# A change to a kernel

A Trainium2 kernel in Tile. Each change is traced through the code before it is run; then its result is given, and at the end why.

## The inputs

The reference program's inputs, by name, type and shape:

~~~text
L0_attn_X: float32 [4, 512, 512]
L0_attn_ln_w: float32 [512]
L0_attn_ln_b: float32 [512]
L0_attn_W_in: float32 [512, 1536]
L0_attn_W_out: float32 [512, 512]
L0_ffn_gate_w: float32 [512, 64]
L0_ffn_bias: float32 [64]
L0_ffn_w_gate: float32 [64, 512, 192]
L0_ffn_w_up: float32 [64, 512, 192]
L0_ffn_w_down: float32 [64, 192, 512]
L0_ffn_ws_gate: float32 [512, 192]
L0_ffn_ws_up: float32 [512, 192]
L0_ffn_ws_down: float32 [192, 512]
~~~

## The kernel

This version passes the check below. Parts that the changes do not touch are left out, as marked.

~~~python
import math
from contextlib import ExitStack
import concourse.bass as bass
import concourse.tile as tile
from concourse import mybir
from concourse.masks import make_identity
from concourse._compat import with_exitstack
F32 = mybir.dt.float32
BF = mybir.dt.bfloat16
U32 = mybir.dt.uint32
I32 = mybir.dt.int32
AF = mybir.ActivationFunctionType
ALU = mybir.AluOpType
AX = mybir.AxisListType
P = 128
B, S, D = 4, 512, 512
T = B * S
NT = T // P
TPB = S // P
DC = D // P
H, DH = 16, 32
HG = P // DH
NC = H // HG
ROT = DH // 2
E, K, F = 64, 6, 192
G, KG = 8, 4
EG = E // G
FH = F // 2
CAP = 96
NEG, BIG = -3.0e38, 3.0e38
EPS = 1e-5
SA, SB = 12, 8
XW = D + E
WS, WX = 2, 3
FC = F - P
GA = 6
W_SCALE = 0.25 * 2.5
class Pieces:
    def __init__(self):
        self.left, self.deferred, self.later = [], [], []
    def add(self, pieces):
        self.left.extend(pieces)
    def take(self):
        if self.left:
            self.left.pop(0)[1]()
    def short(self):
        if self.left and self.left[0][0] < 1.0:
            self.take()
    def long(self, keep=0):
        if sum(p[0] >= 1.0 for p in self.left) > keep:
            self.short()
            self.take()
    def flush(self, n=0):
        todo, self.deferred = self.deferred + self.later[:n], []
        del self.later[:n]
        for go in todo:
            go()
    def all(self):
        while self.left:
            self.take()
            self.flush()
        self.flush(len(self.later))
@with_exitstack
def macaron_kernel(ctx: ExitStack, tc: tile.TileContext, X, ln_w, ln_b, W_in, W_out, gate_w, bias,
                   w_gate, w_up, w_down, ws_gate, ws_up, ws_down, rope, out):
    nc = tc.nc
    X = X.flatten_outer_dims()
    out = out.flatten_outer_dims()
    const = ctx.enter_context(tc.tile_pool(name="const", bufs=1))
    small = ctx.enter_context(tc.tile_pool(name="small", bufs=4))
    xp = ctx.enter_context(tc.tile_pool(name="xp", bufs=B))
    late = ctx.enter_context(tc.tile_pool(name="late", bufs=1))
    wp = ctx.enter_context(tc.tile_pool(name="wp", bufs=WS))
    dram = ctx.enter_context(tc.tile_pool(name="dram", bufs=1, space=bass.MemoryType.DRAM))
    gw = const.tile([P, DC, E], F32, name="gw")
    nc.scalar.dma_start(gw, gate_w.rearrange("(p c) e -> p c e", c=DC))
    bias_h = const.tile([P, E], F32, name="bias_h")
    nc.scalar.dma_start(bias_h, bias.partition_broadcast(P))
    nc.gpsimd.tensor_scalar(bias_h, bias_h, 0.5, None, ALU.add)
    wsgu = const.tile([P, 2, DC, F], F32, name="wsgu")
    wsd = const.tile([FH, 2, D], F32, name="wsd")
    lnw_b = const.tile([P, D], F32, name="lnw_b")
    lnb_b = const.tile([P, D], F32, name="lnb_b")
    rope_sb = const.tile([P, TPB, 2 * ROT], F32, name="rope_sb")
    ident = const.tile([P, P], F32, name="ident")
    make_identity(nc, ident)
    ones = const.tile([P, P], BF, name="ones")
    nc.gpsimd.memset(ones, 1.0)
    before = const.tile([P, P], BF, name="before")
    nc.gpsimd.affine_select(out=before, in_=ones, compare_op=ALU.is_gt, fill=0.0, base=0,
                            pattern=[[1, P]], channel_multiplier=-1)
    ones8 = const.tile([P, G, G], F32, name="ones8")
    nc.gpsimd.memset(ones8, 1.0)
    lower = const.tile([P, G, G], F32, name="lower")
    nc.gpsimd.affine_select(out=lower, in_=ones8, compare_op=ALU.is_gt, fill=0.0, base=0,
                            pattern=[[1, G], [-1, G]], channel_multiplier=0)
    digit_a = const.tile([P, SA, EG], BF, name="digit_a")
    nc.gpsimd.iota(digit_a, pattern=[[1, SA], [0, EG]], base=1, channel_multiplier=0,
                   allow_small_or_imprecise_dtypes=True)
    digit_b = const.tile([P, SB, EG], BF, name="digit_b")
    nc.gpsimd.iota(digit_b, pattern=[[1, SB], [0, EG]], base=0, channel_multiplier=0,
                   allow_small_or_imprecise_dtypes=True)
    part_1 = const.tile([P, 1], F32, name="part_1")
    nc.gpsimd.iota(part_1, pattern=[[0, 1]], base=1, channel_multiplier=1, allow_small_or_imprecise_dtypes=True)
    part_2 = const.tile([P, 1], F32, name="part_2")
    nc.gpsimd.iota(part_2, pattern=[[0, 1]], base=1 + P, channel_multiplier=1, allow_small_or_imprecise_dtypes=True)
    dump = const.tile([P, 1], F32, name="dump")
    nc.gpsimd.iota(dump, pattern=[[0, 1]], base=T + 1, channel_multiplier=1, allow_small_or_imprecise_dtypes=True)
    same = const.tile([CAP, EG], BF, name="same")
    sel = const.tile([CAP, SB, SA, SB], BF, name="sel")
    pick = const.tile([P, NC, P], F32, name="pick")
    with tc.tile_pool(name="once", bufs=1) as once:
        pick1 = once.tile([P, NC, P], F32, name="pick1")
# ... lines 114 to 119 left out
        eyes = once.tile([CAP, EG, SA], BF, name="eyes")
# ... lines 121 to 124 left out
        band = once.tile([CAP, SA], BF, name="band")
# ... lines 126 to 129 left out
    zero = const.tile([P, XW], F32, name="zero")
    nc.gpsimd.memset(zero, 0.0)
    def row_stats(rows, mv=None):
        mv = small.tile([P, len(rows), 2], F32, tag=f"mv{len(rows)}", name="mv") if mv is None else mv
        for i, r in enumerate(rows):
            st = small.tile([P, 6], F32, tag="st", name="st")
            nc.vector.bn_stats(st, r)
            nc.vector.bn_aggr(mv[:, i, :], st)
        return mv
    def rsqrt(v, n):
        c, rs = (small.tile([P, n], F32, tag=f"{t}{n}", name=t) for t in ("c", "rs"))
        half = small.tile([P, n], I32, tag=f"half{n}", name="half")
        nc.vector.tensor_single_scalar(half, v.bitcast(I32), 1, ALU.arith_shift_right)
        nc.vector.tensor_scalar(rs.bitcast(I32), half, -1.0, float(0x5f3759df), ALU.mult, ALU.add)
        for k in range(3):
            nc.vector.scalar_tensor_tensor(c, rs, -0.5, rs, ALU.mult, ALU.mult)
            nc.vector.tensor_mul(c, c, v)
            nc.vector.scalar_tensor_tensor(rs, c, 1.5, rs, ALU.add, ALU.mult)
            if k == 0:
                yield
        return rs
    def norm_stats(mv, n):
        v = small.tile([P, n], F32, tag=f"v{n}", name="v")
        nc.vector.tensor_scalar(v, mv[:, :, 1], EPS, None, ALU.add)
        return (yield from rsqrt(v, n))
    def both_stats(mv, n):
        v = small.tile([P, 2, n], F32, tag=f"vv{n}", name="vv")
        nc.vector.tensor_scalar(v[:, 0], mv[:, :, 1], EPS, None, ALU.add)
        nc.vector.tensor_scalar(v[:, 1], mv[:, :, 1], 1.0 + EPS, EPS * EPS, ALU.mult, ALU.add)
        return (yield from rsqrt(v.rearrange("p w n -> p (w n)"), 2 * n))
    def transposed(dst, src, n, w, rows, pool, copy):
        ps = pool.tile([P, 512], F32, tag="ps", name="ps_t")
        view = ps[:w, :n * rows].rearrange("p (c r) -> p c r", c=n)
        for c in range(n):
            nc.tensor.transpose(view[:, c, :], src[:, c * w:(c + 1) * w], ident[:rows, :rows])
        return copy(dst, view)
    def gate_up(bT, weights, rows, psum, pool, bufs):
        gu = psum.tile([P, 512], F32, tag="ps", name="gu")
        for c in range(DC):
            nc.tensor.matmul(gu[:rows, :2 * F].rearrange("p (w f) -> p w f", w=2),
                             lhsT=bT[:, c, :], rhs=weights[:, :, c, :], start=c == 0, stop=c == DC - 1)
        sg, h = pool(bufs)
        nc.scalar.activation(sg[:rows], gu[:rows, 0:F], AF.Tanh, scale=0.5)
        def products():
            nc.vector.scalar_tensor_tensor(sg[:rows], sg[:rows], 1.0, gu[:rows, 0:F], ALU.add, ALU.mult)
            nc.vector.tensor_mul(h[:rows], sg[:rows], gu[:rows, F:2 * F])
            return h
        return products
    xn_d = [dram.tile([T + P, XW], F32, tag=f"xn_d{i}", name=f"xn_d{i}") for i in range(2)]
    total = [[dram.tile([T + P, D], F32, tag=f"total{i}{j}", name=f"total{i}{j}") if (i, j) != (1, 0) else out
              for j in range(2)] for i in range(2)]
    def clear(layer, tiles):
        done = [nc.sync.dma_start(total[layer][1][t * P:(t + 1) * P, :], zero[:, :D]).ins for t in tiles]
        if NT in tiles:
            done.append(nc.sync.dma_start(xn_d[layer][T:T + P, :], zero).ins)
            if layer == 0:
                done.append(nc.sync.dma_start(total[layer][0][T:T + P, :], zero[:, :D]).ins)
                done += [nc.sync.dma_start(total[layer][0][t * P:(t + 1) * P, :], zero[:, :D]).ins
                         for t in range(NT - TPB, NT)]
        return done
    SENT = mybir.DependencyInfo(mybir.DependencyClass.Sync, mybir.DependencyReason.DATA)
    loaded = {}
    def load_pair(layer, n, extra):
        slot = (extra if (n + (0 if layer else WS)) % (WS + WX) >= WS else wp).tile([P, 4608], F32, tag="w", name="w")
        wg = slot[:, 0:2 * DC * F].rearrange("p (t c f) -> p t c f", t=2, c=DC)
        wu = slot[:, 2 * DC * F:4 * DC * F].rearrange("p (t c f) -> p t c f", t=2, c=DC)
        wd = slot[:, 4 * DC * F:].rearrange("p (k d) -> p k d", k=3)
        two = slice(2 * n, 2 * n + 2)
        loaded[layer, n] = (wg, wu, wd)
        return [lambda: nc.sync.dma_start(wg, w_gate[two].rearrange("t (p c) f -> p t c f", c=DC)),
                lambda: nc.sync.dma_start(wu, w_up[two].rearrange("t (p c) f -> p t c f", c=DC)),
                lambda: nc.sync.dma_start(wd, w_down[two].rearrange("t f d -> (t f) d").rearrange("(k p) d -> p k d", p=P))]
    def load_now(*args):
        for go in load_pair(*args):
            go()
    class Route:
        def __init__(self, layer):
            self.layer = layer
            self.before_g = const.tile([P, E], BF, tag=f"before{layer}", name="before_g")
            nc.vector.memset(self.before_g, 0.0)
            self.acc = const.tile([CAP, G, 2 * SB, EG], BF, tag="acc", name="acc") if layer else None
            self.en = const.tile([CAP, E], U32, tag="en", name="en")
            self.stats, self.xn, self.xT, self.lgs, self.h, self.hT = {}, {}, {}, {}, {}, {}
            self.M, self.Ms, self.AV, self.late = {}, {}, {}, []
        def use(self, rp, psT, psM, xn_bufs, dig_bufs=1, last=False, held=None):
            self.rp, self.psT, self.psM, self.last = rp, psT, psM, last
            self.xn_bufs, self.dig_bufs, self.xp = xn_bufs, dig_bufs, (late, TPB)
            self.sums = held and [held.tile([P, 512], F32, tag="ps", name="o") for _ in range(2)]
            for o in self.sums or []:
                nc.tensor.matmul(o[:CAP], lhsT=zero.bitcast(BF)[:, :CAP], rhs=zero.bitcast(BF)[:, :512], start=True, stop=False)
        def begin(self, g, xs, tiles=range(TPB)):
            for _ in self.ready(g, row_stats([xs[i] for i in tiles]), tiles):
                pass
        def ready(self, g, mv, tiles=range(TPB)):
            n = len(tiles)
            rs = yield from norm_stats(mv, n)
            off = small.tile([P, n], F32, tag=f"off{n}", name="off")
            self.begun = nc.vector.scalar_tensor_tensor(off, mv[:, :, 0], -1.0, rs, ALU.mult, ALU.mult).ins
            for k, i in enumerate(tiles):
                self.stats[g, i] = rs[:, k:k + 1], off[:, k:k + 1]
        def row(self, g, xs, i):
            t = g * TPB + i
            xn = self.rp.tile([P, D], F32, tag="xn", name="xn", bufs=self.xn_bufs)
            rs, off = self.stats.pop((g, i))
            nc.scalar.activation(xn.rearrange("p (c q) -> p q c", c=DC), xs[i].rearrange("p (q c) -> p q c", c=DC),
                                 AF.Identity, scale=rs, bias=off)
            nc.sync.dma_start(xn_d[self.layer][t * P:(t + 1) * P, 0:D], xn)
            self.xn[g, i] = xn
        def turn(self, g, i):
            xT = self.xp[0].tile([P, DC, P], F32, tag="xT", name="xT", bufs=self.xp[1])
            transposed(xT, self.xn.pop((g, i)), DC, P, P, self.psT, nc.scalar.copy)
            self.xT[g, i] = xT
        def score(self, g, i):
            lg = self.psM.tile([P, 512], F32, tag="ps", name="lg")
            for c in range(DC):
                nc.tensor.matmul(lg[:, :E], lhsT=self.xT[g, i][:, c, :], rhs=gw[:, c, :],
                                 start=c == 0, stop=c == DC - 1)
            if g not in self.lgs:
                self.lgs[g] = self.rp.tile([P, TPB, E], F32, tag="lgs", name="lgs")
            nc.scalar.activation(self.lgs[g][:, i, :], lg[:, :E], AF.Tanh, scale=0.5)
        def choose(self, g):
            for _ in self.choices(g):
                pass
        def choices(self, g):
            rp, tanhs = self.rp, self.lgs[g]
            sb = rp.tile([P, TPB, E], F32, tag="sb", name="sb", bufs=1)
# ... lines 256 to 258 left out
            m1 = rp.tile([P, TPB * G, 4], F32, tag="m1", name="m1", bufs=1)
            m2 = rp.tile([P, TPB * G, 4], F32, tag="m2", name="m2", bufs=1)
            mt = rp.tile([P, TPB * G, 2], F32, tag="mt", name="mt", bufs=1)
# ... lines 262 to 269 left out
            grp = rp.tile([P, TPB, G], F32, tag="grp", name="grp")
# ... lines 271 to 273 left out
            gt = rp.tile([P, TPB, G, G], F32, tag="gt", name="gt", bufs=1)
            eq = rp.tile([P, TPB, G, G], F32, tag="eq", name="eq", bufs=1)
            nc.vector.tensor_tensor(gt, other, own, ALU.is_gt)
            nc.vector.tensor_tensor(eq, other, own, ALU.is_equal)
            eqv = eq.rearrange("p t g j -> p t (g j)")
            nc.vector.tensor_tensor(
                eqv, eqv, lower.rearrange("p g j -> p (g j)").unsqueeze(1).to_broadcast([P, TPB, G * G]),
                ALU.mult)
            yield
            nc.vector.tensor_add(gt, gt, eq)
            rank = rp.tile([P, TPB, G], F32, tag="rank", name="rank")
            nc.vector.tensor_reduce(rank, gt, AX.X, ALU.add)
            inn = rp.tile([P, TPB * G], F32, tag="inn", name="inn")
            off = rp.tile([P, TPB * G], F32, tag="off", name="off")
            rankf = rank.rearrange("p t g -> p (t g)")
            nc.vector.tensor_scalar(inn, rankf, float(KG), None, ALU.is_lt)
            nc.vector.tensor_scalar(off, rankf, float(KG), NEG, ALU.is_ge, ALU.mult)
            yield
            nc.vector.tensor_tensor(gs, gs, inn.unsqueeze(2).to_broadcast([P, TPB * G, EG]), ALU.mult)
            sx = rp.tile([P, TPB, E + 8 - K], F32, tag="gt", name="sx", bufs=1)
# ... lines 294 to 299 left out
            top = rp.tile([P, TPB, 8], F32, tag="top", name="top")
# ... lines 301 to 303 left out
            sy = rp.tile([P, TPB, E + 8 - K], F32, tag="eq", name="sy", bufs=1)
# ... lines 305 to 307 left out
            M = rp.tile([P, TPB, E], BF, tag="M", name="M", bufs=2 - self.layer)
            nc.vector.tensor_tensor(M, sx[:, :, :E], sy[:, :, :E], ALU.not_equal)
            Ms = rp.tile([P, TPB, E], BF, tag="Ms", name="Ms", bufs=2 - self.layer)
# ... lines 311 to 317 left out
            wt = rp.tile([P, TPB, E], F32, tag="sb", name="wt", bufs=1)
            nc.vector.scalar_tensor_tensor(wt, tanhs, 1.0, M, ALU.add, ALU.mult)
            den = rp.tile([P, TPB], F32, tag="den", name="den")
            nc.vector.tensor_reduce(den, wt, AX.X, ALU.add)
            nc.vector.reciprocal(den, den)
            nc.vector.tensor_scalar(den, den, W_SCALE, None, ALU.mult)
            nc.vector.tensor_tensor(wt, wt, den.unsqueeze(2).to_broadcast([P, TPB, E]), ALU.mult)
            self.late.append((xn_d[self.layer][g * S:(g + 1) * S, D:XW].rearrange("(t p) e -> p t e", p=P), wt))
        def count(self, g):
            rp, M, Ms = self.rp, self.M.pop(g), self.Ms.pop(g)
            pp = self.psM.tile([P, 512], F32, tag="ps", name="pp")
            n = TPB * E
            nc.tensor.matmul(pp[:, :n], lhsT=before, rhs=M.rearrange("p t e -> p (t e)"), start=True, stop=False)
            nc.tensor.matmul(pp[:, :n], lhsT=ones, rhs=Ms.rearrange("p t e -> p (t e)"), start=False, stop=True)
            ppv = pp[:, :n].rearrange("p (t e) -> p t e", t=TPB)
            q = rp.tile([P, TPB, E], I32, tag="eq", name="q", bufs=1)
            nc.vector.tensor_copy(q, ppv)
            nc.vector.tensor_single_scalar(q, q, SB.bit_length() - 1, ALU.arith_shift_right)
            lo = rp.tile([P, TPB, E], BF, tag="lo", name="lo", bufs=1)
            nc.vector.scalar_tensor_tensor(lo, q, -float(SB), ppv, ALU.mult, ALU.add)
            nc.vector.scalar_tensor_tensor(M, ppv, float(CAP), M, ALU.is_lt, ALU.mult)
            hv = rp.tile([P, TPB, E], BF, tag="hv", name="hv", bufs=1)
            nc.vector.scalar_tensor_tensor(hv, q, 1.0, M, ALU.add, ALU.mult)
            self.hv, self.lo = hv, lo
        def digits(self, g, i):
            rp, n = self.rp, 2
            hi, lo = [t[:, i:i + n, :].rearrange("p t (g e) -> p (t g) e", g=G) for t in (self.hv, self.lo)]
            V = rp.tile([P, n * G, 2, SB * EG], BF, tag="V", name="V", bufs=self.dig_bufs)
            nc.vector.tensor_tensor(V[:, :, 1, :].rearrange("p t (b e) -> p t b e", b=SB),
                                    lo.unsqueeze(2).to_broadcast([P, n * G, SB, EG]),
                                    digit_b.unsqueeze(1).to_broadcast([P, n * G, SB, EG]), ALU.is_equal)
            A = rp.tile([P, n * G, SA, EG], BF, tag="A", name="A", bufs=self.dig_bufs)
            nc.vector.tensor_tensor(A, hi.unsqueeze(2).to_broadcast([P, n * G, SA, EG]),
                                    digit_a.unsqueeze(1).to_broadcast([P, n * G, SA, EG]), ALU.is_equal)
            self.AV[g, i] = A, V
        def tokens(self, g, i):
            V = self.AV[g, i][1]
            for j, part in enumerate((part_1, part_2)):
                r = slice(j * G, (j + 1) * G)
                nc.scalar.activation(V[:, r, 0, :], V[:, r, 1, :], AF.Copy, scale=part)
            if self.sums:
                nc.scalar.activation(V[:, :, 1, :], V[:, :, 1, :], AF.Copy, scale=float((g * TPB + i) // 2))
        def spread(self, g, i, psum=None):
            (A, V), n, h = self.AV.pop((g, i)), 2, G // 2
            pair, pairs = (g * TPB + i) // n, NT // n
            for k in range(2):
                o = self.sums[k] if self.sums else (psum or self.psM).tile([P, 512], F32, tag="ps", name="o")
                ov = o[:CAP].rearrange("p (g w e) -> p g w e", g=h, e=EG)
                for q in range(h):
                    for j in range(n):
                        r = j * G + k * h + q
                        nc.tensor.matmul(ov[:, q].rearrange("p w e -> p (w e)"),
                                         lhsT=A[:, r].rearrange("p a e -> p (a e)"),
                                         rhs=V[:, r].rearrange("p w b -> p (w b)"),
                                         start=j == 0 and not self.sums,
                                         stop=j == n - 1 and (not self.sums or (pair, q) == (pairs - 1, h - 1)))
                if self.sums:
                    continue
                to = self.acc[:, k * h:(k + 1) * h]
                index_o, which_o = ov[:, :, :SB], ov[:, :, SB:]
                index, which = to[:, :, :SB], to[:, :, SB:]
                if pair == 0:
                    nc.vector.tensor_copy(index, index_o)
                    nc.vector.memset(which, 0.0)
                else:
                    nc.vector.tensor_tensor(index, index_o, index, ALU.add)
                    nc.vector.scalar_tensor_tensor(which, which_o, float(pair), which, ALU.mult, ALU.add)
        def finish(self, psum=None):
            Z = self.rp.tile([CAP, 2, SB, G, EG], BF, tag="Z", name="Z", bufs=1)
            parts = [(0, self.acc)] if not self.sums else [
                (k * (G // 2), o[:CAP].rearrange("p (g w e) -> p g w e", g=G // 2, e=EG)) for k, o in enumerate(self.sums)]
            for at, part in parts:
                n = part.shape[1]
                nc.vector.tensor_tensor(Z.rearrange("p v b g e -> p (v b) g e")[:, :, at:at + n, :],
                                        part.rearrange("p g w e -> p w g e"),
                                        same.unsqueeze(1).unsqueeze(1).to_broadcast([CAP, 2 * SB, n, EG]), ALU.mult)
            ps = (psum or self.psM).tile([P, 512], F32, tag="ps", name="slots")
            for b in range(SB):
                nc.tensor.matmul(ps[:CAP, :2 * E].rearrange("p (v e) -> p v e", v=2),
                                 lhsT=sel[:, b].rearrange("p a b -> p (a b)"),
                                 rhs=Z[:, :, b].rearrange("p v g e -> p v (g e)"), start=b == 0, stop=b == SB - 1)
            pt = self.rp.tile([CAP, 2, E], F32, tag="pt", name="pt", bufs=1)
            nc.vector.tensor_copy(pt, ps[:CAP, :2 * E].rearrange("p (v e) -> p v e", v=2))
            none = self.rp.tile([CAP, E], F32, tag="none", name="none", bufs=1)
            nc.vector.tensor_scalar(none, pt[:, 0], 0.0, dump[:CAP], ALU.is_equal, ALU.mult)
            nc.vector.scalar_tensor_tensor(pt[:, 0], pt[:, 1], float(2 * P), pt[:, 0], ALU.mult, ALU.add)
            nc.vector.scalar_tensor_tensor(self.en, pt[:, 0], -1.0, none, ALU.add, ALU.add)
        def gate(self, g, i, bufs=None):
            self.h[g, i] = gate_up(self.xT.pop((g, i)), wsgu, P, self.psM, self.hidden, bufs)
            if bufs is None:
                self.product(g, i)
        def hidden(self, bufs):
            if self.last:
                both = late.tile([P, DC, P], F32, tag="xT", name="sg", bufs=TPB).rearrange("p c q -> p (c q)")
                return both[:, :F], both[:, F:2 * F]
            both = late.tile([P, 2, F], F32, tag="sg", name="sg")
            return both[:, 0, :], both[:, 1, :]
        def product(self, g, i):
            self.h[g, i] = self.h[g, i]()
        def turn_h(self, g, i):
            if self.last:
                hT = late.tile([P, DC, P], F32, tag="xT", name="hT", bufs=TPB)[:FH, 0:2, :]
            else:
                hT = late.tile([FH, 2, P], F32, tag="hT", name="hT")
            transposed(hT, self.h.pop((g, i)), 2, FH, P, self.psT, nc.scalar.copy)
            self.hT[g, i] = hT
        def down(self, g, xs, i, store=True):
            t = g * TPB + i
            so = self.psM.tile([P, 512], F32, tag="ps", name="so")
            hT = self.hT.pop((g, i))
            for c in range(2):
                nc.tensor.matmul(so, lhsT=hT[:, c, :], rhs=wsd[:, c, :], start=c == 0, stop=c == 1)
            nc.vector.scalar_tensor_tensor(xs[i], so, 0.25, xs[i], ALU.mult, ALU.add)
            if store:
                self.late.append((total[self.layer][0][t * P:(t + 1) * P, :], xs[i]))
        def store(self):
            for to, tile_ in self.late:
                nc.sync.dma_start(to, tile_)
            self.late = []
    def experts(layer, en, extra, psA, psB, psD, also):
        with ExitStack() as s:
            ep = s.enter_context(tc.tile_pool(name=f"ep{layer}", bufs=2))
            rows = {}
            def load_rows(e):
                xr = ep.tile([CAP, XW], F32, tag="xr", name="xr", bufs=GA + 5)
                nc.gpsimd.indirect_dma_start(
                    out=xr, out_offset=None, in_=xn_d[layer],
                    in_offset=bass.IndirectOffsetOnAxis(ap=en[:, e:e + 1], axis=0))
                rows[e] = xr
            bTs, hTs = {}, {}
            def turn(e):
                bTs[e] = ep.tile([P, DC, CAP], F32, tag="bT", name="bT", bufs=4)
                transposed(bTs[e], rows[e], DC, P, CAP, psA, nc.vector.tensor_copy)
            def hidden(n):
# ... lines 452 to 454 left out
                for w in (wg, wu):
                    ps = psB.tile([P, 512], F32, tag="ps", name="gu")
# ... lines 457 to 469 left out
                sg = ep.tile([P, 3 * CAP], F32, tag="sg", name="sg")
                hT = ep.tile([P, 3, CAP], F32, tag="hT", name="hT")
# ... lines 472 to 475 left out
            def down(n):
                wd, hT = loaded.pop((layer, n))[2], hTs.pop(n)
                eos = [psD.tile([P, 512], F32, tag="ps", name="eo") for _ in range(2)]
                for k in range(2):
                    nc.tensor.matmul(eos[k][:CAP], lhsT=hT[:, k, :], rhs=wd[:, 2 * k, :], start=True, stop=False)
                for k in range(2):
                    r = slice(k * FC, (k + 1) * FC)
                    nc.tensor.matmul(eos[k][:CAP], lhsT=hT[r, 2, :], rhs=wd[r, 1, :], start=False, stop=True)
                for k in range(2):
                    e = 2 * n + k
                    ob = ep.tile([CAP, D], F32, tag="ob", name="ob", bufs=4)
                    nc.scalar.activation(ob, eos[k][:CAP], AF.Copy, scale=rows.pop(e)[:, D + e:D + e + 1])
                    nc.gpsimd.indirect_dma_start(
                        out=total[layer][k], in_=ob, in_offset=None,
                        out_offset=bass.IndirectOffsetOnAxis(ap=en[:, e:e + 1], axis=0),
                        compute_op=ALU.add, **(dict(bounds_check=T - 1, oob_is_err=False) if layer and not k else {}))
# ... lines 492 to 510 left out
    def load(b, i, op=None):
        rows = slice((b * TPB + i) * P, (b * TPB + i + 1) * P)
        if b < B - 1:
            x = xp.tile([P, D], F32, tag=f"x{i}", name=f"x{i}")
# ... lines 515 to 517 left out
        if b == 0:
            odd = op.tile([P, 2, S], F32, tag="pT", name="odd")[:, 0, :]
            nc.sync.dma_start(odd, total[0][1][rows, :])
            return odd
        for k in range(1 if b < B - 1 else 0, 2):
            nc.gpsimd.dma_start(x, total[0][k][rows, :], accum_op=ALU.add, max_dma_last_dim=D)
    win = []
    def load_win(k):
        if k % 2 == 0:
            slot = wp.tile([P, 4608], F32, tag="w", name="w")
            win.extend(slot[:, h * DC * D:(h + 1) * DC * D].rearrange("p (c f) -> p c f", c=DC) for h in range(2))
        nc.sync.dma_start(win[k], (W_out if k == 3 else W_in[:, k * D:(k + 1) * D]).rearrange("(c p) f -> p c f", p=P))
    with ExitStack() as s:
        extra = s.enter_context(tc.tile_pool(name="wx0", bufs=WX))
        psA = s.enter_context(tc.tile_pool(name="psA", bufs=2, space=bass.MemoryType.PSUM))
        psB = s.enter_context(tc.tile_pool(name="psB", bufs=2, space=bass.MemoryType.PSUM))
        psD = s.enter_context(tc.tile_pool(name="psD", bufs=4, space=bass.MemoryType.PSUM))
        with ExitStack() as f:
            rp = f.enter_context(tc.tile_pool(name="rp0", bufs=2))
            f.enter_context(tc.manual_schedule(engines={mybir.EngineType.SP, mybir.EngineType.Activation, mybir.EngineType.DVE}))
            xs = []
            for t in range(NT):
                g, i = divmod(t, TPB)
                x = xp.tile([P, D], F32, tag=f"x{i}", name=f"x{i}")
# ... lines 542 to 551 left out
            route.xp = rp, 2 * TPB
            rest = [go for n in range(WS + WX) for go in load_pair(0, n, extra)]
            more = [lambda t=t: clear(0, (t,)) for t in range(NT + 1)]
            more += [lambda: nc.sync.dma_start(rope_sb, rope.rearrange("(i p) c -> p i c", p=P)),
                     lambda: nc.sync.dma_start(lnw_b, ln_w.partition_broadcast(P)),
                     lambda: nc.sync.dma_start(lnb_b, ln_b.partition_broadcast(P))]
            def some(n):
                for todo in (rest, more):
                    for _ in range(min(n, len(todo))):
                        todo.pop(0)()
# ... lines 562 to 575 left out
            def spread(g, i):
                route.tokens(g, i)
                route.spread(g, i)
                if i == 0:
                    route.digits(g, 2)
            def count(g):
                route.count(g)
                route.digits(g, 0)
            def choice(g, n):
                for _ in range(n):
                    next(choices[g], None)
            choices = {g: route.choices(g) for g in range(1, B)}
            for g in range(B - 1):
                ahead = g + 2 if g + 2 < B else None
                if ahead:
                    route.row(ahead, xs[ahead], 0)
                if g + 2 == B - 1:
                    route.xp = late, TPB
                for i in range(TPB + 1):
                    if i > 0:
                        route.turn_h(g, i - 1)
                    if i < TPB:
                        route.gate(g, i, 1)
                        if ahead:
# ... lines 600 to 603 left out
                        if i == 0:
                            count(g)
                        elif i < 3:
                            spread(g, 2 * i - 2)
                        choice(g + 1, 1)
                        route.product(g, i)
                        choice(g + 1, 1)
                    if i > 0:
                        route.down(g, xs[g], i - 1)
                    route.store()
                    some(1)
            count(B - 1)
            for i in range(0, TPB, 2):
                spread(B - 1, i)
            route.finish()
            route.store()
            some(len(more))
        def also(n):
            for k in range(2 * n - E + 6, 2 * n - E + 8):
                if 0 <= k < 4:
                    load_win(k)
        experts(0, route.en, extra, psA, psB, psD, also)
    with ExitStack() as s:
        qp = s.enter_context(tc.tile_pool(name="qp", bufs=2))
        op = s.enter_context(tc.tile_pool(name="op", bufs=4))
        vp = s.enter_context(tc.tile_pool(name="vp", bufs=2))
        ap = s.enter_context(tc.tile_pool(name="ap", bufs=2))
        rp = s.enter_context(tc.tile_pool(name="rp1", bufs=1))
        psS = s.enter_context(tc.tile_pool(name="psS", bufs=3, space=bass.MemoryType.PSUM))
        psT = s.enter_context(tc.tile_pool(name="psT", bufs=2, space=bass.MemoryType.PSUM))
        s.enter_context(tc.manual_schedule(engines={mybir.EngineType.Activation, mybir.EngineType.DVE}))
        route = Route(1)
        route.use(rp, psT, psT, 2)
        class Banks:
            def tile(self, shape, dtype, tag, name):
                return psS.tile([P, 2, S], F32, tag="sc", name=name)[:, 0, :]
        nmq = qp.tile([P, TPB, P], F32, name="nmq", bufs=1)
        nmv = nmq.rearrange("p q (j r) -> p q j r", j=HG)
        xas[B - 1] = xs[B - 1]
        xs, stats, qT, kT, v, nmT, keyed = xas, {}, {}, {}, {}, {}, {}
        work = Pieces()
        def places(b):
            qT[b] = qp.tile([P, DC, S], F32, tag="qT", name="qT")
            kT[b] = qp.tile([P, DC, S], F32, tag="kT", name="kT")
            v[b] = vp.tile([P, TPB, D], F32, tag="v", name="v")
        def first(b, mv, tiles=range(TPB)):
            n = len(tiles)
            rs = yield from both_stats(mv, n)
            off, up = (small.tile([P, n], F32, tag=f"{t}{n}", name=t) for t in ("foff", "up"))
            nc.vector.scalar_tensor_tensor(off, mv[:, :, 0], -1.0, rs[:, 0:n], ALU.mult, ALU.mult)
            nc.vector.tensor_scalar(up, rs[:, 0:n], 1.0, None, ALU.add)
            for k, i in enumerate(tiles):
                stats[b, i] = mv[:, k, 0:1], rs[:, n + k:n + k + 1], off[:, k:k + 1], up[:, k:k + 1]
        def stat_later(b, mv, i):
            work.later.append(lambda: row_stats([xs[b][i]], mv[:, i:i + 1, :]))
        def steps_later(steps):
            work.later.extend([lambda: next(steps, None)] * 2)
        def summed(b):
            mv = small.tile([P, TPB, 2], F32, tag="mv4", name="mv")
            for i in range(TPB):
                stat_later(b, mv, i)
            steps_later(first(b, mv))
        def qkv(b):
            lns, lTs, qks = {}, {}, {}
            def row(i):
                if b == 0:
                    nc.vector.tensor_add(xs[b][i], xs[b][i], odds.pop(0))
                    if i + 2 < TPB:
                        odds.append(load(0, i + 2, op))
                    if i == 1:
                        for later in range(1, B):
                            for k in range(TPB):
                                load(later, k)
                    for _ in first(b, row_stats(xs[b][i:i + 1]), (i,)):
                        pass
                while (b, i) not in stats:
                    work.flush(1)
                m, rr, _, _ = stats[b, i]
                lns[i] = ap.tile([P, D], F32, tag="row", name="ln", bufs=1)
                nc.vector.scalar_tensor_tensor(lns[i], xs[b][i], m, lnw_b, ALU.subtract, ALU.mult)
                nc.vector.scalar_tensor_tensor(lns[i], lns[i], rr, lnb_b, ALU.mult, ALU.add)
            def turn(i):
                lTs[i] = ap.tile([P, DC, P], F32, tag="lT", name="lT")
                transposed(lTs[i], lns.pop(i), DC, P, P, psT, nc.scalar.copy)
            def proj(i, n):
                if n == 0 and i + 1 < TPB:
                    row(i + 1)
                pq = psT.tile([P, 512], F32, tag="ps", name="pq")
# ... lines 692 to 697 left out
                qk = ap.tile([P, H, DH], F32, tag="qk", name="qk")
                rt = ap.tile([P, H, ROT], F32, tag="rt", name="rt")
# ... lines 700 to 702 left out
            def turned(i, qk, rt):
                cosb = rope_sb[:, i, 0:ROT].unsqueeze(1).to_broadcast([P, H, ROT])
                sinb = rope_sb[:, i, ROT:2 * ROT]
                for o in range(2):
                    nc.vector.tensor_tensor(
                        rt[:, :, o:ROT:2], qk[:, :, 1 - o:ROT:2],
                        sinb[:, o:ROT:2].unsqueeze(1).to_broadcast([P, H, ROT // 2]), ALU.mult)
                nc.vector.tensor_tensor(qk[:, :, 0:ROT], qk[:, :, 0:ROT], cosb, ALU.mult)
                nc.vector.tensor_add(qk[:, :, 0:ROT], qk[:, :, 0:ROT], rt)
            def heads(i, n):
                to = (qT, kT)[n][b][:, :, i * P:(i + 1) * P]
                if n == 0:
                    transposed(to, qks.pop((i, n)), DC, P, P, psT, lambda d, f: nc.scalar.activation(
                        d, f, AF.Copy, scale=1.0 / math.sqrt(DH)))
                else:
                    keyed[b] = transposed(to, qks.pop((i, n)), DC, P, P, psT, nc.scalar.copy).ins
                    _, _, off, up = stats[b, i]
                    nc.scalar.activation(xs[b][i], xs[b][i], AF.Identity, scale=up, bias=off)
            pieces = [(0.1, lambda: row(0)), (0.5, lambda: turn(0))]
            for i in range(TPB):
# ... lines 723 to 728 left out
                pieces.append((0.5, lambda i=i: heads(i, 1)))
            return pieces
        def project(b):
            mv = small.tile([P, TPB, 2], F32, tag="mv4", name="mv")
            def part(q):
                po = psT.tile([P, 512], F32, tag="ps", name="po")
                for c in range(NC):
                    nc.tensor.matmul(po, lhsT=qT[b][:, c, q * P:(q + 1) * P], rhs=win[3][:, c, :],
                                     start=c == 0, stop=c == NC - 1)
                nc.vector.tensor_add(xs[b][q], xs[b][q], po)
                if b < B - 1:
                    stat_later(b, mv, q)
                    if q == TPB - 1:
                        steps_later(route.ready(b, mv))
            return [(3.4, lambda q=q: part(q)) for q in range(TPB)]
        def early_rows(b):
            def part(i):
                while (b, i) not in route.stats:
                    work.flush(1)
                route.row(b, xs[b], i)
            return [(0.1, lambda i=i: part(i)) for i in range(2)]
        rest = (1.0, lambda: None)
        def scored(b, chosen):
            def part(i):
                route.score(b, i)
                if i + 2 < TPB:
                    route.row(b, xs[b], i + 2)
                if i == TPB - 1:
                    steps = route.choices(b)
                    chosen.append(lambda: next(steps, None))
                    work.later[:0] = chosen * 7
            pieces = [(0.5, lambda: route.turn(b, 0)), rest]
            for i in range(TPB):
                if i + 1 < TPB:
                    pieces.append((0.5, lambda i=i: route.turn(b, i + 1)))
                pieces.append((1.4, lambda i=i: part(i)))
            return pieces
        def gated(b):
            def part(i):
                route.store()
                if i > 0:
                    route.down(b, xs[b], i - 1)
                route.gate(b, i)
            def last():
                route.down(b, xs[b], TPB - 1)
                route.store()
            pieces = []
            for i in range(TPB):
                if i > 0:
                    pieces.append((0.3, lambda i=i: route.turn_h(b, i - 1)))
                pieces.append((4.3, lambda i=i: part(i)))
            return pieces + [(0.3, lambda: route.turn_h(b, TPB - 1)), (1.7, last)]
        def queued(b, chosen):
            def last():
                while work.later and work.later[0] in chosen:
                    work.flush(1)
                route.store()
                route.count(b)
            def digits(i):
                if i > 0:
                    route.spread(b, i - 2)
                route.digits(b, i)
            pieces = [(1.7, last)]
            for i in (0, 2):
                pieces += [(0.6, lambda i=i: digits(i)), (1.0, lambda i=i: route.tokens(b, i)), rest]
            pieces.append((0.6, lambda: route.spread(b, 2)))
            return pieces
        def sums(b, pieces, keep):
            sm = vp.tile([P, TPB, HG, NC], F32, tag="sm", name="sm")
            for c in range(NC):
                for q in range(TPB):
                    scs = [psS.tile([P, 2, S], F32, tag="sc", name="sc") for _ in range(2)]
                    for j in range(HG):
                        rows = slice(j * DH, (j + 1) * DH)
                        nc.tensor.matmul(scs[j // 2][:, j % 2, :], lhsT=qT[b][rows, c, q * P:(q + 1) * P],
                                         rhs=kT[b][rows, c, :], start=True, stop=True)
                    for pair in range(2):
                        nc.vector.tensor_reduce(nmv[:, q, 2 * pair:2 * pair + 2, c], scs[pair], AX.X, ALU.max,
                                                negate=True)
                    pieces.flush(1)
                    pieces.short()
                    for j in range(HG):
                        nc.scalar.activation(scs[j // 2][:, j % 2, :], scs[j // 2][:, j % 2, :], AF.Exp,
                                             bias=nmq[:, q, j * DH + c:j * DH + c + 1],
                                             accum_out=sm[:, q, j, c:c + 1])
                    pieces.long(keep)
            nc.scalar.activation(sm, sm, AF.Ln)
            nc.vector.tensor_tensor(nmv[:, :, :, 0:NC], nmv[:, :, :, 0:NC], sm, ALU.subtract)
        def rows_of_sums(b):
            nmT[b] = qp.tile([P, S], F32, tag="nmT", name="nmT", bufs=1)
            ps = psT.tile([P, 512], F32, tag="ps", name="ps_m")
            for q in range(TPB):
                nc.tensor.transpose(ps[:, q * P:(q + 1) * P], nmq[:, q, :], ident)
            nc.scalar.copy(nmT[b], ps)
        def context(b, pieces, room):
            cx = {}
            def scores(c, kt):
                scs = [psS.tile([P, 2, S], F32, tag="sc", name="sct") for _ in range(2)]
                for j in range(HG):
                    rows = slice(j * DH, (j + 1) * DH)
                    nc.tensor.matmul(scs[j // 2][:, j % 2, :], lhsT=kT[b][rows, c, kt * P:(kt + 1) * P],
                                     rhs=qT[b][rows, c, :], start=True, stop=False)
                for j in range(HG):
                    rows = slice(j * DH, j * DH + NC)
                    nc.tensor.matmul(scs[j // 2][:, j % 2, :], lhsT=pick[rows, c, :],
                                     rhs=nmT[b][rows, :], start=False, stop=True)
                return scs
            def exps(scs):
                pTs = [op.tile([P, 2, S], F32, tag="pT", name="pT") for _ in range(2)]
                for pair in range(2):
                    nc.scalar.activation(pTs[pair], scs[pair], AF.Exp)
                return pTs
            def values(c, kt, pTs):
                if kt == 0:
                    if room:
                        cx[c] = psT.tile([P, 512], F32, tag="ps", name="cx")
                    elif c % 2 == 0:
                        both = psS.tile([P, 2, S], F32, tag="sc", name="cx")
                        cx[c], cx[c + 1] = both[:, 0, :], both[:, 1, :]
                for j in range(HG):
                    h = c * HG + j
                    nc.tensor.matmul(cx[c][j * DH:(j + 1) * DH, :], lhsT=v[b][:, kt, h * DH:(h + 1) * DH],
                                     rhs=pTs[j // 2][:, j % 2, :], start=kt == 0, stop=kt == TPB - 1)
                if kt == TPB - 1:
                    nc.vector.tensor_copy(qT[b][:, c, :], cx.pop(c))
            held = None
            for c in range(NC):
                for kt in range(TPB):
                    scs = scores(c, kt)
                    pieces.short()
                    pTs = exps(scs)
                    if held is not None:
                        values(*held)
                    pieces.long()
                    pieces.flush(2)
                    held = (c, kt, pTs)
            values(*held)
        pieces, following = qkv(0), qkv(1)
# ... lines 867 to 869 left out
        for i in range(TPB + 1):
# ... lines 871 to 874 left out
            if i > 0:
                route0.turn_h(B - 1, i - 1)
                route0.down(B - 1, xs[B - 1], i - 1, False)
        nc.vector.memset(nmq, 0.0)
        places(0)
        places(1)
        work.add(pieces)
        done = 0
        while work.left:
            work.take()
            done += 1
            if done == len(pieces) // 3:
                summed(1)
            work.flush(1)
        work.add(following)
        for ins in clear(1, range(NT + 1)):
            tc.add_manual_dep(ins, keyed[0].name, SENT, reason="behind the loads of the sums")
        chosen = []
        for b in range(B):
            if b > 0:
                pieces = project(b - 1)
                if b + 1 < B:
                    places(b + 1)
                    following = qkv(b + 1)
                    pieces.insert(3, following.pop(0))
                    work.add(pieces + following + early_rows(b - 1))
                else:
                    work.add(pieces + gated(b - 2) + early_rows(b - 1) + scored(b - 1, chosen) + gated(b - 1))
            sums(b, work, 2)
            work.all()
            if b + 2 == B:
                load_now(1, 0, None)
            rows_of_sums(b)
            if b == 0:
                summed(2)
                summed(3)
            elif b < B - 1:
                chosen = []
                work.add(scored(b - 1, chosen) + (gated(b - 1) if b == 1 else []) + [rest, rest] + queued(b - 1, chosen))
            else:
                work.add([rest, rest] + queued(b - 1, chosen))
            context(b, work, b in (0, B - 1))
            work.all()
            chosen = []
        for k, p in enumerate(project(B - 1)):
            p[1]()
            if k > 0:
                route.begin(B - 1, xs[B - 1], (0, 1) if k == 1 else (k,))
        load_now(1, 1, None)
    with ExitStack() as s:
        extra = s.enter_context(tc.tile_pool(name="wx1", bufs=WX))
        for n in range(WS, WS + WX):
            load_now(1, n, extra)
        psA = s.enter_context(tc.tile_pool(name="psA1", bufs=2, space=bass.MemoryType.PSUM))
        psB = s.enter_context(tc.tile_pool(name="psB1", bufs=2, space=bass.MemoryType.PSUM))
        psD = s.enter_context(tc.tile_pool(name="psD1", bufs=4, space=bass.MemoryType.PSUM))
        with ExitStack() as f:
            g = B - 1
            route.use(f.enter_context(tc.tile_pool(name="rp2", bufs=1)), psA, psD, TPB, 2, True)
# ... lines 934 to 948 left out
            route.count(g)
            route.store()
            for i in (0, 2):
                route.digits(g, i)
                route.gate(g, 2 + i // 2, TPB)
                route.tokens(g, i)
            for i in (0, 2):
                route.spread(g, i, psB)
            route.finish(psB)
            for i in range(TPB):
                route.product(g, i)
                route.turn_h(g, i)
                if i > 0:
                    route.down(g, xs[g], i - 1)
            route.down(g, xs[g], TPB - 1)
            route.store()
        experts(1, route.en, extra, psA, psB, psD, lambda n: None)
        for t in range(NT):
            rows = slice(t * P, (t + 1) * P)
            nc.gpsimd.dma_start(out[rows, :], total[1][1][rows, :], accum_op=ALU.add, max_dma_last_dim=D)
_INS = ['L0_attn_X', 'L0_attn_ln_w', 'L0_attn_ln_b', 'L0_attn_W_in', 'L0_attn_W_out', 'L0_ffn_gate_w',
        'L0_ffn_bias', 'L0_ffn_w_gate', 'L0_ffn_w_up', 'L0_ffn_w_down', 'L0_ffn_ws_gate', 'L0_ffn_ws_up',
        'L0_ffn_ws_down']
def _rope_table():
    import numpy as np
    f = np.float32
    inv = f(1.0) / np.power(f(10000.0), np.arange(0, ROT, 2, dtype=f) / f(ROT)).astype(f)
    ang = np.arange(S, dtype=f)[:, None] * inv[None, :]
    cos, sin = np.repeat(np.cos(ang), 2, axis=1), np.repeat(np.sin(ang), 2, axis=1)
    sin[:, 0::2] *= f(-1.0)
    return np.ascontiguousarray(np.concatenate([cos, sin], axis=1).astype(f))
def kernel(**inputs):
    import numpy as _np
# ... lines 982 to 989 left out
    for name, a in given.items():
        arrays[f"in_{name}_dram"] = a
        args.append(nc.dram_tensor(f"in_{name}_dram", a.shape, _mybir.dt.from_np(a.dtype), kind="ExternalInput").ap())
    args.append(nc.dram_tensor("out_0_dram", (B, S, D), _mybir.dt.float32, kind="ExternalOutput").ap())
    with _tile.TileContext(nc) as tc:
        macaron_kernel(tc, *args)
    r = _run(nc, [arrays], core_ids=[0])
    return r.results[0]["out_0_dram"]
~~~

## The check

Each version is built for the chip and then run in the instruction-level simulator with its race detector on. The run must end, and the outputs must be finite and agree with the reference within bounds. A version can fail by a data race, a semaphore race, a deadlock, NaN or inf, wrong values, a read of memory that it has not written, or a refusal by the build. The simulator fills memory that was never written with NaN and refuses most reads of bytes that still belong to an earlier tile. Tile gives a tile its slot at its first write; tiles of one tag take their slots in the order in which the code first writes them, while other ready work may be reordered; a deadlock over slots is found when the kernel is built.

## Change 1, to the kernel above

~~~diff
--- before.py
+++ after.py
@@ -329,8 +329,10 @@
             n = TPB * E
             nc.tensor.matmul(pp[:, :n], lhsT=before, rhs=M.rearrange("p t e -> p (t e)"), start=True, stop=False)
             nc.tensor.matmul(pp[:, :n], lhsT=ones, rhs=Ms.rearrange("p t e -> p (t e)"), start=False, stop=True)
-            ppv = pp[:, :n].rearrange("p (t e) -> p t e", t=TPB)
-            q = rp.tile([P, TPB, E], I32, tag="eq", name="q", bufs=1)
+            return lambda: self.counted(pp[:, :n].rearrange("p (t e) -> p t e", t=TPB), M)
+        def counted(self, ppv, M):
+            rp = self.rp
+            q = rp.tile([P, TPB, E], I32, tag="eq" if self.layer else "q", name="q", bufs=1)
             nc.vector.tensor_copy(q, ppv)
             nc.vector.tensor_single_scalar(q, q, SB.bit_length() - 1, ALU.arith_shift_right)
             lo = rp.tile([P, TPB, E], BF, tag="lo", name="lo", bufs=1)
@@ -573,18 +575,10 @@
                     some(1)
                 if t == TPB:
                     route.choose(0)
-            def spread(g, i):
-                route.tokens(g, i)
-                route.spread(g, i)
-                if i == 0:
-                    route.digits(g, 2)
-            def count(g):
-                route.count(g)
-                route.digits(g, 0)
-            def choice(g, n):
-                for _ in range(n):
-                    next(choices[g], None)
             choices = {g: route.choices(g) for g in range(1, B)}
+            def choice(g):
+                next(choices[g], None)
+            queues = None
             for g in range(B - 1):
                 ahead = g + 2 if g + 2 < B else None
                 if ahead:
@@ -596,25 +590,38 @@
                         route.turn_h(g, i - 1)
                     if i < TPB:
                         route.gate(g, i, 1)
+                        choice(g + 1)
                         if ahead:
                             route.turn(ahead, i)
                             route.score(ahead, i)
                             if i + 1 < TPB:
                                 route.row(ahead, xs[ahead], i + 1)
+                        route.product(g, i)
                         if i == 0:
-                            count(g)
-                        elif i < 3:
-                            spread(g, 2 * i - 2)
-                        choice(g + 1, 1)
-                        route.product(g, i)
-                        choice(g + 1, 1)
+                            if g > 0:
+                                route.spread(g - 1, 2)
+                            queues = route.count(g)
+                        choice(g + 1)
+                        if i == 0:
+                            queues()
+                            route.digits(g, 0)
+                        elif i == 1:
+                            route.tokens(g, 0)
+                        elif i == 2:
+                            route.spread(g, 0)
+                            route.digits(g, 2)
+                        elif i == 3:
+                            route.tokens(g, 2)
                     if i > 0:
                         route.down(g, xs[g], i - 1)
                     route.store()
                     some(1)
-            count(B - 1)
+            route.spread(B - 2, 2)
+            route.count(B - 1)()
             for i in range(0, TPB, 2):
-                spread(B - 1, i)
+                route.digits(B - 1, i)
+                route.tokens(B - 1, i)
+                route.spread(B - 1, i)
             route.finish()
             route.store()
             some(len(more))
@@ -769,26 +776,24 @@
                 if i > 0:
                     route.down(b, xs[b], i - 1)
                 route.gate(b, i)
-            def last():
-                route.down(b, xs[b], TPB - 1)
-                route.store()
             pieces = []
             for i in range(TPB):
                 if i > 0:
                     pieces.append((0.3, lambda i=i: route.turn_h(b, i - 1)))
                 pieces.append((4.3, lambda i=i: part(i)))
-            return pieces + [(0.3, lambda: route.turn_h(b, TPB - 1)), (1.7, last)]
+            return pieces
         def queued(b, chosen):
             def last():
+                route.down(b, xs[b], TPB - 1)
                 while work.later and work.later[0] in chosen:
                     work.flush(1)
                 route.store()
-                route.count(b)
+                route.count(b)()
             def digits(i):
                 if i > 0:
                     route.spread(b, i - 2)
                 route.digits(b, i)
-            pieces = [(1.7, last)]
+            pieces = [(0.3, lambda: route.turn_h(b, TPB - 1)), (1.7, last)]
             for i in (0, 2):
                 pieces += [(0.6, lambda i=i: digits(i)), (1.0, lambda i=i: route.tokens(b, i)), rest]
             pieces.append((0.6, lambda: route.spread(b, 2)))
@@ -899,7 +904,7 @@
                     pieces.insert(3, following.pop(0))
                     work.add(pieces + following + early_rows(b - 1))
                 else:
-                    work.add(pieces + gated(b - 2) + early_rows(b - 1) + scored(b - 1, chosen) + gated(b - 1))
+                    work.add(pieces + [rest, rest] + early_rows(b - 1) + scored(b - 1, chosen) + gated(b - 1))
             sums(b, work, 2)
             work.all()
             if b + 2 == B:
@@ -910,7 +915,7 @@
                 summed(3)
             elif b < B - 1:
                 chosen = []
-                work.add(scored(b - 1, chosen) + (gated(b - 1) if b == 1 else []) + [rest, rest] + queued(b - 1, chosen))
+                work.add(scored(b - 1, chosen) + gated(b - 1) + queued(b - 1, chosen))
             else:
                 work.add([rest, rest] + queued(b - 1, chosen))
             context(b, work, b in (0, B - 1))
@@ -946,7 +951,7 @@
             route.choose(g)
             for i in (0, 1):
                 route.gate(g, i, TPB)
-            route.count(g)
+            route.count(g)()
             route.store()
             for i in (0, 2):
                 route.digits(g, i)
~~~

### Trace

1. The diff, hunk by hunk.
- Hunk 1: `count` ends after its two matmuls into `pp` (psM, tag "ps") and returns a closure. `counted` holds the VectorE part. In layer 0, `q` moves from tag "eq" to a new tag "q" (bufs=1).
- Hunk 2: the helpers `spread` and `count` go. `choice(g)` makes one `next`.
- Hunk 3: the layer-0 loop is reordered: `choice`, `product`, `count`, `queues()`, `digits`, `tokens`, `spread`. Tags V and A (dig_bufs), hv, lo, M, and psM slots are touched.
- Hunk 4: `gated` loses its final `turn_h(b,3)` and `down(b,3)`. `queued` gains them. Touched: late tags hT, sg, and psT.
- Hunks 5 and 6: `gated(b-2)` leaves the b=3 `sums` phase. `gated(b-1)` joins every middle `context` phase.
- Hunk 7: `route.count(g)()` in the last block.

2. Number of `next` calls. Each trip i<4 still calls `choice(g+1)` twice, so 8 calls are made per g, as before. `choices[g+1]` has advanced equally far when `count(g+1)` pops `M` and `Ms` at i=0 of the next g. The first call now comes before `route.score(ahead,i)`. It reads `lgs[g+1]`. For g=1 and g=2 that tile was scored fully in iteration g-1, where ahead = g+1. For g=0 the scoring of `lgs[1]` lies in lines 562 to 575, which are left out. The loop never scored group 1 in the old order either. No unwritten `lgs` read follows from the printed lines.

3. Tag "q". At i=0 both `choice` calls precede `queues()`. The printed body writes `eq` (tag "eq", bufs=1) before a yield and reads it after that yield, in `tensor_add(gt, gt, eq)`. A `q` under the same tag written between the two would deadlock. The new tag removes that sharing. q(g) is read only inside `counted`, so q(g+1) waits on earlier instructions only. The size is 4·64·4 = 1024 bytes per partition. The SBUF total cannot be formed from the printed lines, so a space refusal remains a small open risk. In layer 1 the tag stays "eq", and `last()` drains `chosen` before `count`.

4. V and A in layer 0, taking the strictest case dig_bufs=1 (the `use` call for layer 0 is left out).
- g=0: digits(0,0) at i=0, tokens(0,0) at i=1, spread(0,0) then digits(0,2) at i=2, tokens(0,2) at i=3.
- g=1, i=0: spread(0,2), count(1), digits(1,0).
- After the loop: spread(2,2), count(3), then digits, tokens and spread for i=0 and i=2.
Every new V or A is written after the spread that reads the previous one. Pairs reach `acc` in order 0 to 7. Pair 0 does the `tensor_copy` and `memset(which, 0.0)` first. hv and lo of group g are last read by digits(g,2) at i=2, before `counted(g+1)` rewrites them. No cycle arises here.

5. M in layer 0 has bufs=2. M(g) is read by `count(g)` and updated in `counted` at i=0. M(g+1) takes the other slot. M(g+2) is written a whole iteration after `counted(g)`. The group-to-group state `before_g` is used in lines 311 to 317, left out. Choices still run in group order.

6. psM pressure at i=0, g=1. `gu` is held until `product`. `lg` is freed by its Tanh. `product` runs, two `o` tiles are taken and freed by the adds, and `pp` is held across `choice` until `queues()`. The printed lines of `choices` allocate no PSUM tile. `product` now precedes spread and count, so at most gu and lg, or later pp alone, are held open. This fits even two slots. The tag "sg" write in `gate(g,i+1)` follows `product(g,i)` and `turn_h(g,i)`.

7. Coverage in layer 1.
- b=1 context: scored(0), gated(0), queued(0).
- b=2 context: scored(1), gated(1), queued(1).
- b=3 sums: scored(2), gated(2). b=3 context: queued(2).
`gated` makes gate 0..3, turn_h 0..2 and down 0..2. `queued` adds turn_h 3 and down 3. Each tile is handled once. `route.store()` in `last()` follows down 3, so `xs[b][3]` is stored before `count`. Group 3 is handled in the last block.

8. Does `last()` still finish the choices before `count`? `part(3)` puts `chosen * 7` at the front of `work.later`. For b=1 and b=2, `chosen` is the same list for `scored` and `queued`, and the while loop drains what is left. For b=3, `work.all()` after `sums` flushes all of `later`. The weight store that a choice appends to `self.late` is sent at the latest by the `store()` after the drain. A `store()` inside `gated` while a choice is unfinished only sends what is already listed.

9. psT slots in `context`. psT has 2 slots. `room` is true for b=0 and b=3, so `cx[c]` holds a psT slot from kt=0 to kt=3. At b=3 the queue is now rest, rest, turn_h(2,3), last, digits, tokens, and so on. Does any piece need two psT tiles at once?
- `turn_h`: one `ps_t`, released by the `nc.scalar.copy` issued right behind it.
- `down`: `so`, released by the following `scalar_tensor_tensor`.
- `count(b)()`: `pp`, with `counted` called at once.
- `spread`: two `o` tiles one after the other, each read before the next is written.
Each needs one slot beside `cx`. cx[c] is copied out in `values(c,3)` before cx[c+1] is first written. For b=1 and b=2 `cx` lives in psS, which leaves both psT slots for `gate` (whose `gu` is released at once, because bufs is None calls `product`). No slot cycle appears.

10. The tile `h(2,3)` now lives from the b=3 `sums` phase into `context`. It has late tag "sg", bufs=1. The next "sg" write would be a `gate`. No gate is issued before turn_h(2,3), and the last block has `last=True` and uses tag "xT". `rows_of_sums` in between uses psT briefly and qp. hT(2,3) follows down(2,2), which has read hT(2,2).

11. xT tag (late, bufs TPB=4). `scored(b)` writes four xT tiles, and `gate` pops them. Now gated(1) comes directly after scored(1), so all four slots are read before scored(2) writes. The `xs[b]` updates by `down` come after `route.row(b,·)` for all four tiles. Rows 0 and 1 come from `early_rows`, and rows 2 and 3 from `scored`, all earlier in the queue.

12. Queue length. `context` has 16 trips, each taking short pieces and one long one. Any remainder is run by `work.all()` after `values(*held)`, which keeps the order. In the b=3 `sums` phase, `early_rows(2)` waits with `work.flush(1)` for `route.stats`. `project(2)` has queued `route.ready` before it, so the loop ends.

13. Hunk 7 runs both halves back to back, which is the old sequence. No new operand kinds, engines or manual semaphores appear. Tile tracks the dependencies of the moved instructions.

14. Weighing. No certain fault was found. The open risks are the extra 1 KiB of tag "q" against SBUF and the yield positions in the left-out parts of `choices`. The riskiest new access is `turn_h(2,3)` and `down(2,3)` beside the held `cx` in two-slot psT. It is closed by `return copy(dst, view)` and the `scalar_tensor_tensor` on `so`, which release each slot at once. The version is forecast to pass.

Verdict before the run: it passes the check (chance of passing: 80 in 100).

### Result

The version passed the check. It also gave the right result on a Trainium2 chip.

## Why change 1 passed

A near version deadlocked:

~~~text
DeadlockException: Deadlock detected!
Tile w_1525 (needed by I-1526, InstDMACopy from kernel.py::199) is waiting for a slot of tag 'w' (without tag= or offset=, a tile's tag is its name) of pool 'wx0' (bufs=3); all of that tag's slots are held by w_201, w_202, w_203.
Tile q_589 (needed by I-590, InstTensorCopy from kernel.py::336) is waiting for a slot of tag 'eq' of pool 'rp0' (bufs=1); all of that tag's slots are held by eq_585.
If the tiles on a line above must be live at the same time, raise bufs= for their tag or give some of them another tag.
  line 999, in kernel: with _tile.TileContext(nc) as tc:
~~~

From that version to this one:

~~~diff
--- before.py
+++ after.py
@@ -333,5 +333,5 @@
         def counted(self, ppv, M):
             rp = self.rp
-            q = rp.tile([P, TPB, E], I32, tag="eq", name="q", bufs=1)
+            q = rp.tile([P, TPB, E], I32, tag="eq" if self.layer else "q", name="q", bufs=1)
             nc.vector.tensor_copy(q, ppv)
             nc.vector.tensor_single_scalar(q, q, SB.bit_length() - 1, ALU.arith_shift_right)
~~~

The weak place is the single slot of tag "eq" in pool rp0. `choices` writes `eq` (`tag="eq"`, `bufs=1`), yields, and after the yield reads it again in `nc.vector.tensor_add(gt, gt, eq)`. The old loop ran `count(g)` at `i == 0` before both `choice` calls, so `q` held that slot before `eq` was written. The change puts `queues()` after two `choice(g + 1)` calls.

The message shows what follows with the shared tag: q_589, needed by the copy I-590, waits for the slot of tag 'eq' held by eq_585. The reader that frees eq_585 is likely that `tensor_add`, written later for the same engine, whose order `tc.manual_schedule` likely fixes. The wait of w_1525 is likely a consequence: w_201 to w_203 are freed by `experts`, which needs the stuck routing. Such a build gives no program.

The rule comes from the message: tiles live at the same time need more `bufs` or separate tags. `tag="eq" if self.layer else "q"` gives `q` its own slot in layer 0, 4·64·4 = 1024 bytes per partition. Layer 1 keeps "eq". There the `while work.later and work.later[0] in chosen` loop, or `work.all()`, runs the queued choice steps before `route.count(b)()`, and the last block calls `route.choose(g)` first.

The trace in hindsight. Step 3 decided it, though step 14 ranked psT as riskiest.

Step 4 is false: "Pairs reach `acc` in order 0 to 7. Pair 0 does the `tensor_copy`". In layer 0 `acc` is `None`, so `spread` must accumulate into the two `self.sums` tiles and `continue`.

Step 6 is false: "two `o` tiles are taken and freed by the adds". They are the held `self.sums` tiles, live until `finish`. "Fits even two slots" therefore rests on the left-out `use` call.

Steps 2, 3 and 5 rested on left-out lines (scoring of group 1, yields, `before_g`). The pass settles the space for tag "q" and the yield positions; the message confirms `eq` is live at `queues()`.

To carry over. When a change moves a tile's first write to between two steps of a generator, list the `bufs=1` tags that the generator holds across that yield and check that the moved tile uses none of them. Check which branch a layer takes (`acc` or `self.sums`) before counting its PSUM slots.
